# A change to a kernel

A Trainium2 kernel in Tile for eight cores. Each change is traced through the code before it is run; then its result is given, and at the end why.

## The inputs

From the reference program:

~~~python
kernel_name = 'mk_recurrent_d2_jaxref_r8_f7e1cc'
~~~

The reference program's inputs, by name, type and shape, before any split over the cores:

~~~text
L0_attn_x: bfloat16 [4, 256, 256]
L0_attn_Wq: bfloat16 [256, 256]
L0_attn_Wk: bfloat16 [256, 256]
L0_attn_Wv: bfloat16 [256, 256]
L0_attn_Wo: bfloat16 [256, 256]
L0_ffn_router_weight: bfloat16 [16, 256]
L0_ffn_router_bias: bfloat16 [16]
L0_ffn_gate_up_proj: bfloat16 [16, 256, 512]
L0_ffn_gate_up_proj_bias: bfloat16 [16, 512]
L0_ffn_down_proj: bfloat16 [16, 256, 256]
L0_ffn_down_proj_bias: bfloat16 [16, 256]
L1_attn_Wqk: bfloat16 [256, 256]
L1_attn_bqk: bfloat16 [256]
L1_attn_Wv: bfloat16 [256, 256]
L1_attn_bv: bfloat16 [256]
L1_attn_Wu: bfloat16 [256, 256]
L1_attn_bu: bfloat16 [256]
L1_attn_Wo: bfloat16 [256, 256]
L1_attn_bo: bfloat16 [256]
L1_attn_ln_g: bfloat16 [256]
L1_attn_ln_b: bfloat16 [256]
L1_ffn_router_w: bfloat16 [256, 32]
L1_ffn_w_gate: bfloat16 [32, 256, 96]
L1_ffn_w_up: bfloat16 [32, 256, 96]
L1_ffn_w_down: bfloat16 [32, 96, 256]
L1_ffn_ws_gate: bfloat16 [256, 512]
L1_ffn_ws_up: bfloat16 [256, 512]
L1_ffn_ws_down: bfloat16 [512, 256]
~~~

## The kernel

This version passes the check below.

~~~python
import numpy as np
import ml_dtypes
from concourse import mybir
import concourse.bass as bass
AF = mybir.ActivationFunctionType
AL = mybir.AluOpType
AX = mybir.AxisListType
ET = mybir.EngineType
BF = mybir.dt.bfloat16
F16 = mybir.dt.float16
F32 = mybir.dt.float32
NEG = -1.0e30
SILU_CAP = 11.914 / (1.0 + np.exp(-11.914))
def input_shard_spec():
    return {
        "L0_attn_x": (("core_a", "core_b"), None, None),
        "L0_ffn_gate_up_proj": ("hbm", None, None),
        "L0_ffn_gate_up_proj_bias": ("hbm", None),
        "L0_ffn_down_proj": ("hbm", None, None),
    }
def _tables():
    bf = ml_dtypes.bfloat16
    ident = np.eye(128)
    blk = (np.arange(128)[:, None] // 16 == np.arange(128)[None, :] // 16)
    t16 = np.concatenate([ident, blk], 1).astype(np.float16)
    swap = np.zeros((128, 128))
    e = np.arange(128)
    swap[(e // 16) * 16 + (e % 16 + 8) % 16, e] = 1.0
    ip = np.concatenate([ident, swap], 1).astype(bf)
    i = np.arange(128) % 8
    sign = np.where((np.arange(128) % 16) // 8 == 0, -1.0, 1.0)
    inv = 1.0 / 10000.0 ** (i / 8.0)
    colm = (np.arange(128)[:, None] // 16 % 2 == np.arange(2)[None, :]).astype(np.float64)
    csf = np.zeros((128, 514), np.float32)
    key = np.arange(256)
    ang = inv[:, None] * key[None, :]
    csf[:, 0:256] = np.cos(ang)
    csf[:, 256:512] = np.sin(ang) * sign[:, None]
    csf[:, 512:514] = colm
    msk = np.zeros((2, 128, 4, 128))
    sele = np.zeros((2, 128, 2, 128), np.float16)
    for p in range(2):
        q = 2 * np.arange(64) + p
        m = np.where(key[None, 0:128] <= q[:, None], 0.0, NEG)
        for g in range(4):
            for half in range(2):
                msk[p, 32 * g:32 * g + 32, half] = m[32 * half:32 * half + 32]
                for r in range(32):
                    msk[p, 32 * g + r, 2 + half, [32 * half + r, 64 + 32 * half + r]] = 1.0
                sele[p, 32 * g + 8 * p + 4 * half + g, half, :] = 1.0
    selm = np.zeros((128, 4, 128))
    for g in range(4):
        for j in range(4):
            selm[32 * g + j, j, :] = -1.0
    return t16, ip, csf, msk.astype(bf), sele, selm.astype(bf)
def kernel(tc, ins, outs):
    nc = tc.nc
    V, S, G, T, SP = nc.vector, nc.scalar, nc.gpsimd, nc.tensor, nc.sync
    t16_n, ip_n, csf_n, msk_n, sele_n, selm_n = _tables()
    t16_d = nc.inline_tensor(t16_n, name="t16")
    ip_d = nc.inline_tensor(ip_n, name="ip")
    csf_d = nc.inline_tensor(csf_n, name="csf")
    msk_d = nc.inline_tensor(msk_n, name="msk")
    sele_d = nc.inline_tensor(sele_n, name="sele")
    selm_d = nc.inline_tensor(selm_n, name="selm")
    pid = nc.partition_id()
    par = pid % 2
    rap = (pid + 1) % 2
    pair = (pid // 2) * 2
    mate = pair + rap
    with (
        tc.sbuf_pool(name="sb", bufs=1) as sb,
        tc.sbuf_pool(name="wk", bufs=3) as wk,
        tc.psum_pool(name="ps", bufs=1) as pp,
    ):
        def ps(tag, bufs, dt):
            return pp.tile([128, 512 if dt == F32 else 1024], dt, tag=tag, bufs=bufs, name="p" + tag)
        def pM(dt=F32):
            return ps("M", 7, dt)
        def pZ(dt=F32):
            return ps("Z", 1, dt)
        def st(shape, dt, name):
            return sb.tile(shape, dt, name=name)
        oth_all = st([128, 8, 256], BF, "oth_all")
        kv_all = st([128, 8, 256], BF, "kv_all")
        fin = st([128, 8, 256], BF, "fin")
        xt = st([128, 2, 256], BF, "xt")
        SP.dma_start(out=xt[:], in_=ins["L0_attn_x"][0].rearrange("(s p) d -> p s d", p=128))
        ip = st([128, 256], BF, "ip")
        S.dma_start(out=ip[:], in_=ip_d[:, :])
        idb = ip[:, 0:128]
        def wsq(name, eng=SP):
            t = st([128, 2, 256], BF, "w_" + name)
            eng.dma_start(out=t[:], in_=ins[name][:, :].rearrange("(c p) d -> p c d", p=128))
            return t
        wk_ = wsq("L0_attn_Wk")
        t16 = st([128, 256], F16, "t16")
        S.dma_start(out=t16[:], in_=t16_d[:, :])
        id16 = t16[:, 0:128]
        blk = t16[:, 128:256]
        wq_ = wsq("L0_attn_Wq")
        wr = st([16, 256], BF, "wr")
        S.dma_start(out=wr[:], in_=ins["L0_ffn_router_weight"][:, :])
        gub = st([8, 512], BF, "gub")
        S.dma_start(out=gub[:], in_=ins["L0_ffn_gate_up_proj_bias"][:, :])
        rb = st([128, 16], BF, "rb")
        V.memset(rb[:], 0.0)
        wgu = st([128, 8, 2, 512], BF, "wgu")
        wd = st([128, 8, 2, 256], BF, "wd")
        def ld_g(e):
            SP.dma_start(out=wgu[:, e], in_=ins["L0_ffn_gate_up_proj"][e].rearrange("(c p) f -> p c f", p=128))
        def ld_d(e):
            SP.dma_start(out=wd[:, e], in_=ins["L0_ffn_down_proj"][e].rearrange("(f p) h -> p f h", p=128))
        ld_g(0)
        SP.dma_start(out=rb[0:1, :], in_=ins["L0_ffn_router_bias"][:].unsqueeze(0))
        csf = st([128, 514], F32, "csf")
        SP.dma_start(out=csf[:], in_=csf_d[:, :])
        ld_g(1)
        ld_g(2)
        sele = st([128, 2, 128], F16, "sele")
        SP.dma_start(out=sele[:], in_=sele_d[bass.ds(par, 1), :, :, :].rearrange("a p e f -> p (a e) f"))
        ld_g(3)
        msk = st([128, 4, 128], BF, "msk")
        SP.dma_start(out=msk[:], in_=msk_d[bass.ds(par, 1), :, :, :].rearrange("a p e f -> p (a e) f"))
        ld_g(4)
        ld_g(5)
        wv_ = wsq("L0_attn_Wv")
        ld_d(0)
        ld_d(1)
        ld_g(6)
        ld_d(2)
        ld_d(3)
        ld_g(7)
        selm = st([128, 4, 128], BF, "selm")
        SP.dma_start(out=selm[:], in_=selm_d[:, :, :])
        for e in range(4, 8):
            ld_d(e)
        wo_ = wsq("L0_attn_Wo")
        db = st([16, 256], BF, "db")
        SP.dma_start(out=db[:], in_=ins["L0_ffn_down_proj_bias"][:, :])
        xo = st([128, 256], BF, "xo")
        SP.dma_start(out=xo[:], in_=ins["L0_attn_x"][0, bass.ds(par, 128, step=2), :])
        wqk1 = wsq("L1_attn_Wqk")
        wvu1 = st([128, 2, 512], BF, "wvu1")
        SP.dma_start(out=wvu1[:, :, 0:256], in_=ins["L1_attn_Wv"][:, :].rearrange("(c p) d -> p c d", p=128))
        SP.dma_start(out=wvu1[:, :, 256:512], in_=ins["L1_attn_Wu"][:, :].rearrange("(c p) d -> p c d", p=128))
        brow = st([128, 1024], BF, "brow")
        V.memset(brow[:], 0.0)
        for i, n in enumerate(["L1_attn_bqk", "L1_attn_bv", "L1_attn_bu", "L1_attn_bo"]):
            SP.dma_start(out=brow[0:1, 256 * i:256 * i + 256], in_=ins[n][:].unsqueeze(0))
        wr1 = st([128, 2, 32], BF, "wr1")
        SP.dma_start(out=wr1[:], in_=ins["L1_ffn_router_w"][:, :].rearrange("(c p) d -> p c d", p=128))
        wg1 = st([128, 16, 4, 96], BF, "wg1")
        wu1 = st([128, 16, 4, 96], BF, "wu1")
        wd1 = st([128, 24, 256], BF, "wd1")
        wgr = ins["L1_ffn_w_gate"][:, :, :].rearrange("(k u) (p c) i -> (u p) k (c i)", u=2, c=4)
        wur = ins["L1_ffn_w_up"][:, :, :].rearrange("(k u) (p c) i -> (u p) k (c i)", u=2, c=4)
        wdr = ins["L1_ffn_w_down"][:, :, :].rearrange("e i h -> (e i) h").rearrange("(f p) h -> p f h", p=128)
        wsg = st([128, 2, 512], BF, "wsg")
        wsu = st([128, 2, 512], BF, "wsu")
        lng = st([128, 256], BF, "lng")
        lnb = st([128, 256], BF, "lnb")
        def ld_gu(q):
            ks = slice(4 * q, 4 * q + 4)
            SP.dma_start(out=wg1[:, ks].rearrange("p k c i -> p k (c i)"), in_=wgr[:, ks])
            SP.dma_start(out=wu1[:, ks].rearrange("p k c i -> p k (c i)"), in_=wur[:, ks])
        def ld_dn(q):
            SP.dma_start(out=wd1[:, 6 * q:6 * q + 6], in_=wdr[:, 6 * q:6 * q + 6])
        ld_gu(0)
        SP.dma_start(out=wsg[:], in_=ins["L1_ffn_ws_gate"][:, :].rearrange("(c p) d -> p c d", p=128))
        SP.dma_start(out=wsu[:], in_=ins["L1_ffn_ws_up"][:, :].rearrange("(c p) d -> p c d", p=128))
        ld_gu(1)
        nhalf = st([128, 2], F32, "nhalf")
        G.memset(nhalf[:], -0.5)
        wrm = st([128, 512], BF, "wrm")
        G.memset(wrm[:], 0.0)
        onesb = st([128, 128], BF, "onesb")
        V.memset(onesb[:], 0.0)
        V.memset(onesb[0:1, :], 1.0)
        vv = st([128, 2, 256], F16, "vv")
        one16 = st([128, 32], F16, "one16")
        G.memset(one16[:], 1.0)
        with (
            tc.collective(replica_groups=[list(range(8))], shared_outs=[oth_all[:], kv_all[:], fin[:]], sems=6) as cc,
            tc.manual_schedule(engines={ET.PE, ET.Activation, ET.DVE, ET.SP}),
        ):
            sems = list(cc.sems)
            AG = dict(repeat="R p f -> S p R f")
            def xchg(i, out, in_):
                inc = cc.remote_dma_broadcast_einops(out, in_, remote_sem=sems[i], **AG)
                cc.wait_inc(sems[i], inc, acquire=[out])
            S.preload_act_table_set("silu_and_others")
            def warm(n, w=512):
                p_ = pM()
                for _ in range(n):
                    T.matmul(p_[:, 0:w], wrm[:, 0:128], wrm[:, 0:w], start=True, stop=True)
            warm(5)
            def ln_stats(src, n, name):
                stt_ = st([128, n, 6], F32, name + "s")
                mv = st([128, n, 2], F32, name + "mv")
                rs = st([128, n], F32, name + "rs")
                for t in range(n):
                    V.bn_stats(out=stt_[:, t], in_=src(t))
                for t in range(n):
                    V.bn_aggr(out=mv[:, t], in_=stt_[:, t])
                ve = st([128, n], F32, name + "ve")
                V.tensor_scalar(out=ve[:], in0=mv[:, :, 1], scalar1=1e-5, scalar2=None, op0=AL.add)
                G.tensor_tensor(out=rs[:], in0=ve[:], in1=nhalf[:, 0:n], op=AL.pow)
                return mv, rs
            mv, rs = ln_stats(lambda t: xt[:, t], 2, "ln0")
            xn = st([128, 2, 256], F16, "xn")
            for t in range(2):
                V.tensor_scalar(out=xn[:, t], in0=xt[:, t], scalar1=mv[:, t, 0:1], scalar2=rs[:, t:t + 1],
                                op0=AL.subtract, op1=AL.mult)
            def wT2(w, name):
                t = st([128, 2, 2, 2, 128], BF, name)
                ts = []
                for c in range(2):
                    p_ = pM()
                    for e in range(2):
                        T.matmul(p_[:, 256 * e:256 * e + 256], w[:, e, 128 * c:128 * c + 128], ip[:], start=True, stop=True)
                    ts.append(p_)
                def evac(c, on_act):
                    dst = t[:, c].rearrange("p a b k -> p (a b k)")
                    if on_act:
                        S.copy(dst, ts[c][:])
                    else:
                        V.tensor_copy(dst, ts[c][:])
                return t, evac
            wkT, ev_k = wT2(wk_, "wkT")
            pw = pM(BF)
            for c in range(2):
                T.transpose(pw[:, 16 * c:16 * c + 16], wr[:, 128 * c:128 * c + 128], idb[0:16, 0:16])
            ev_k(0, True)
            wrT = st([128, 2, 16], BF, "wrT")
            xT = st([128, 2, 256], F16, "xT")
            xnT = st([128, 2, 256], F16, "xnT")
            pxs = []
            for c in range(2):
                p_ = pM(F16)
                for t in range(2):
                    T.transpose(p_[:, 128 * t:128 * t + 128], xn[:, t, 128 * c:128 * c + 128], id16)
                pto = p_[:, 0:256].rearrange("p (i u) -> p i u", u=2)
                cp = S.copy if c else V.tensor_copy
                for o in range(2):
                    cp(xT[:, c, 128 * o:128 * o + 128].unsqueeze(2), pto[:, :, bass.ds(par if o == 0 else rap, 1)])
                pxs.append(p_)
            V.tensor_copy(wrT[:], pw[:, 0:32].rearrange("p (c e) -> p c e", c=2))
            for c in range(2):
                S.copy(xnT[:, c], pxs[c][:, 0:256])
            ev_k(1, True)
            wqT, ev_q = wT2(wq_, "wqT")
            def router_t(lg, n, nt, name):
                t8 = st([128, nt, 8], F32, name + "t8")
                for t in range(nt):
                    V.max(out=t8[:, t], in_=lg[:, t])
                nm = st([128, nt], F32, name + "nm")
                V.tensor_scalar(out=nm[:], in0=t8[:, :, 0], scalar1=-0.5, scalar2=None, op0=AL.mult)
                tnh = st([128, nt, n], F32, name + "th")
                for t in range(nt):
                    S.activation(out=tnh[:, t], in_=lg[:, t], func=AF.Tanh, scale=0.5, bias=nm[:, t:t + 1])
                return t8, tnh, st([128, nt, n], F32, name + "om")
            def router_e(tnh, om):
                V.tensor_scalar(out=om[:], in0=tnh[:], scalar1=-1.0, scalar2=1.0, op0=AL.mult, op1=AL.add)
                V.reciprocal(om[:], om[:])
                V.scalar_tensor_tensor(out=tnh[:], in0=tnh[:], scalar=1.0, in1=om[:], op0=AL.add, op1=AL.mult)
            def router_b(lg, t8, ex, n, nt, name, fac=None):
                me = st([128, nt, n], F32, name + "me")
                sm = st([128, nt], F32, name + "sm")
                for t in range(nt):
                    V.scalar_tensor_tensor(out=me[:, t], in0=lg[:, t], scalar=t8[:, t, 3:4], in1=ex[:, t], op0=AL.is_ge,
                                           op1=AL.mult, accum_out=sm[:, t:t + 1])
                rc = st([128, nt], F32, name + "rc")
                V.reciprocal(rc[:], sm[:])
                rep = 4 if n == 16 else 1
                o = st([128, nt, rep, 32], F16 if fac is None else F32, name + "o")
                if rep > 1:
                    G.memset(o[:], 0.0)
                for t in range(nt):
                    V.tensor_scalar(out=o[:, t, :, 0:n], in0=me[:, t].unsqueeze(1).broadcast_to([128, rep, n]),
                                    scalar1=rc[:, t:t + 1], scalar2=fac, op0=AL.mult, op1=AL.bypass if fac is None else AL.mult)
                return o
            lg = pM()
            lgv = lg[:, 0:32].rearrange("p (t e) -> p t e", t=2)
            for t in range(2):
                for c in range(2):
                    T.matmul(lgv[:, t], xT[:, c, 128 * t:128 * t + 128], wrT[:, c], start=(c == 0), stop=False)
                T.matmul(lgv[:, t], onesb[:], rb[:], start=False, stop=True)
            gubv = gub[:].rearrange("e (f k g) -> e f k g", f=2, g=2)
            for f in range(2):
                for g in range(2):
                    T.transpose(pw[:, 32 + 16 * f + 8 * g:40 + 16 * f + 8 * g], gubv[:, f, :, g], idb[0:8, 0:8])
            pgb = pw[:, 32:64].rearrange("p (f g e) -> p e f g", f=2, g=2)
            zz = pZ()
            hss = {}
            scb = st([128, 8, 256], F16, "scb")
            def moe_gu(e):
                pg, pu = pM(), pM()
                for dst, gu in ((pg, 0), (pu, 1)):
                    for f in range(2):
                        for c in range(2):
                            T.matmul(dst[:, 256 * f:256 * f + 256],
                                     wgu[:, e, c, 256 * f:256 * f + 256].rearrange("p (k g) -> p k g", g=2)[:, :, gu],
                                     xT[:, c], start=(c == 0), stop=(c == 1))
                return pg, pu
            gls, u1s = {}, {}
            def pair_tile(d, k, name):
                if k not in d:
                    d[k] = wk.tile([128, 2, 512], F16, name=name, bufs=3)
                return d[k]
            def moe_g(e, pg):
                gl = pair_tile(gls, e // 2, "gl")[:, e % 2]
                for f in range(2):
                    S.activation(out=gl[:, 256 * f:256 * f + 256], in_=pg[:, 256 * f:256 * f + 256], func=AF.Silu,
                                 scale=1.702, bias=gbs[:, e, f:f + 1])
            def moe_u(e, pu, on_act):
                u1 = pair_tile(u1s, e // 2, "u1")[:, e % 2]
                for f in range(2):
                    fs = slice(256 * f, 256 * f + 256)
                    if on_act:
                        S.activation(out=u1[:, fs], in_=pu[:, fs], func=AF.Identity, bias=ub[:, e, f:f + 1])
                    else:
                        V.tensor_scalar(out=u1[:, fs], in0=pu[:, fs], scalar1=ub[:, e, f:f + 1], scalar2=8.0, op0=AL.add, op1=AL.min)
            def moe_h(e0, n, pool_mul):
                es = slice(e0 % 2, e0 % 2 + n)
                u1, gl = u1s[e0 // 2][:, es], gls[e0 // 2][:, es]
                u2 = wk.tile([128, 2, 512], F16, name="u2", bufs=2)[:, 0:n]
                V.tensor_scalar(out=u2, in0=u1, scalar1=8.0, scalar2=-6.0, op0=AL.min, op1=AL.max)
                gm = wk.tile([128, 2, 512], F16, name="gm", bufs=2)[:, 0:n]
                V.tensor_scalar(out=gm, in0=gl, scalar1=float(SILU_CAP), scalar2=None, op0=AL.min)
                h = wk.tile([128, 2, 512], F16, name="h", bufs=3)[:, 0:n]
                V.tensor_tensor(out=h, in0=u2, in1=gm, op=AL.mult)
                if pool_mul is None:
                    return h
                moe_hs(e0, n, h, pool_mul)
            def moe_hs(e0, n, h, pool_mul):
                hs = st([128, n, 2, 256], F16, f"hs{e0}")
                (G if pool_mul else V).tensor_tensor(out=hs[:], in0=h.rearrange("p e (f t) -> p e f t", f=2),
                                                     in1=scb[:, e0:e0 + n].unsqueeze(2).broadcast_to([128, n, 2, 256]), op=AL.mult)
                for k in range(n):
                    hss[e0 + k] = hs[:, k]
            def moe_down(e, o, dst):
                for f in range(2):
                    T.matmul(dst[:, 0:256], hss[e][:, f, 128 * o:128 * o + 128], wd[:, e, f],
                             start=(e == 0 and f == 0), stop=(o == 1 and e == 7 and f == 1))
            cos, sin, colm = csf[:, 0:256], csf[:, 256:512], csf[:, 512:514]
            def proj(w, v, rhs, n, dst):
                for m in range(2):
                    for c in range(2):
                        T.matmul(dst[:, m], w[:, c, m, v], rhs(c), start=(c == 0), stop=(c == 1))
            t8, ex, omt = router_t(lgv, 16, 2, "r0")
            gbs = st([128, 8, 2], F32, "gbs")
            V.tensor_scalar(out=gbs[:], in0=pgb[:, :, :, 0], scalar1=1.702, scalar2=None, op0=AL.mult)
            ub = st([128, 8, 2], F32, "ub")
            V.tensor_scalar(out=ub[:], in0=pgb[:, :, :, 1], scalar1=1.0, scalar2=None, op0=AL.add)
            ev_q(0, False)
            ev_q(1, True)
            router_e(ex, omt)
            gu0 = moe_gu(0)
            ka, kb = pM(), pM()
            kav = ka[:].rearrange("p (m k) -> p m k", m=2)
            kbv = kb[:].rearrange("p (m k) -> p m k", m=2)
            proj(wkT, 0, lambda c: xnT[:, c], 256, kav)
            proj(wkT, 1, lambda c: xnT[:, c], 256, kbv)
            qab = pM()
            qav = qab[:].rearrange("p (v m k) -> p v m k", v=2, m=2)
            for v in range(2):
                proj(wqT, v, lambda c: xT[:, c, 0:128], 128, qav[:, v])
            gu1 = moe_gu(1)
            sc = router_b(lgv, t8, ex, 16, 2, "r0")
            pst = pM(F16)
            for t in range(2):
                T.transpose(pst[:, 128 * t:128 * t + 128], sc[:, t].rearrange("p g e -> p (g e)"), id16)
            kt1 = st([128, 2, 256], F32, "kt1")
            kt2 = st([128, 2, 256], F32, "kt2")
            V.tensor_tensor(out=kt1[:], in0=kav, in1=cos.unsqueeze(1).broadcast_to([128, 2, 256]), op=AL.mult)
            V.tensor_tensor(out=kt2[:], in0=kbv, in1=sin.unsqueeze(1).broadcast_to([128, 2, 256]), op=AL.mult)
            kT = st([128, 2, 256], F16, "kT")
            G.tensor_tensor(out=kT[:], in0=kt1[:], in1=kt2[:], op=AL.add)
            scT = st([128, 256], F16, "scT")
            V.tensor_copy(scT[:], pst[:, 0:256])
            cso = csf[:, 0:512].rearrange("p (v i u) -> p v i u", v=2, u=2)
            qt = st([128, 2, 2, 128], F32, "qt")
            for m in range(2):
                V.tensor_tensor(out=qt[:, :, m].unsqueeze(3), in0=qav[:, :, m].unsqueeze(3),
                                in1=cso[:, :, :, bass.ds(par, 1)], op=AL.mult)
            moe_g(0, gu0[0])
            moe_u(0, gu0[1], True)
            moe_g(1, gu1[0])
            moe_u(1, gu1[1], True)
            qT = st([128, 2, 128], F16, "qT")
            V.tensor_tensor(out=qT[:], in0=qt[:, 0], in1=qt[:, 1], op=AL.add)
            def score_bc(half, n_act):
                ts = [pM() for _ in range(4)]
                for g in range(4):
                    rows = slice(32 * g, 32 * g + 32)
                    T.matmul(ts[g][:, 0:256], sele[rows, half], scT[rows, :], start=True, stop=True)
                for g in range(n_act):
                    S.activation(out=scb[:, 4 * half + g], in_=ts[g][:, 0:256], func=AF.Copy, scale=1.0 / 1.702)
                return ts
            def score_ev(half, ts, gs):
                for g in gs:
                    V.tensor_scalar(out=scb[:, 4 * half + g], in0=ts[g][:, 0:256], scalar1=1.0 / 1.702, scalar2=None, op0=AL.mult)
            qbd = st([128, 2, 2, 2, 64], F16, "qbd")
            for j in range(2):
                V.tensor_scalar(out=qbd[:, :, :, j, :], in0=qT[:].rearrange("p c (s q) -> p s c q", s=2),
                                scalar1=colm[:, j:j + 1], scalar2=None, op0=AL.mult)
            mx = st([128, 128], BF, "mx")
            G.memset(mx[:], 0.0)
            def s_mm(slot, gs):
                nk = 128 * (slot + 1)
                ts = {g: pM() for g in gs}
                for c in range(2):
                    for g in gs:
                        rows = slice(32 * g, 32 * g + 32)
                        T.matmul(ts[g][:, nk * c:nk * c + nk], qbd[rows, slot, c].rearrange("p h q -> p (h q)"), kT[rows, c, 0:nk],
                                 start=(c == 0), stop=False)
                vs = {g: ts[g][:, 0:2 * nk].rearrange("p (c k) -> p c k", c=2) for g in gs}
                for half in range(2):
                    for g in gs:
                        rows = slice(32 * g, 32 * g + 32)
                        T.matmul(vs[g][:, :, nk - 128:nk], msk[rows, 2 + half], msk[rows, half:half + 1].broadcast_to([32, 2, 128]),
                                 start=False, stop=(half == 1))
                return vs
            def s_red(slot, vs, gs=None):
                for g in gs or vs:
                    v = vs[g]
                    V.tensor_reduce(out=mx[:, 32 * g + 2 * slot:32 * g + 2 * slot + 2], in_=v, axis=AX.X, op=AL.max)
            pts = {}
            def st_exp(slot):
                nt = slot + 1
                ts = [pM() for _ in range(4)]
                vs = [t[:, 0:256 * nt].rearrange("p (t c k) -> p t c k", t=nt, c=2) for t in ts]
                for kt in range(nt):
                    for c in range(2):
                        for g in range(4):
                            rows = slice(32 * g, 32 * g + 32)
                            T.matmul(vs[g][:, kt, c], kT[rows, c, 128 * kt:128 * kt + 128],
                                     qbd[rows, slot, c].rearrange("p h q -> p (h q)"), start=(kt == 0 and c == 0), stop=False)
                for c in range(2):
                    for g in range(4):
                        rows = slice(32 * g, 32 * g + 32)
                        T.matmul(vs[g][:, :, c], selm[rows, 2 * slot + c], mT[rows].unsqueeze(1).broadcast_to([32, nt, 128]),
                                 start=False, stop=False)
                for half in range(2):
                    for g in range(4):
                        rows = slice(32 * g, 32 * g + 32)
                        qs = slice(32 * half, 32 * half + 32)
                        T.matmul(vs[g][:, slot].rearrange("p c (h q) -> p (c h) q", q=64)[:, :, qs], msk[rows, half],
                                 msk[rows, 2 + half:3 + half, qs].broadcast_to([32, 4, 32]), start=False, stop=(half == 1))
                for g in range(4):
                    e_ = st([128, nt, 2, 2, 64], F16, f"pt{slot}{g}")
                    S.activation(out=e_[:].rearrange("p t c h q -> p (t c h q)"), in_=ts[g][:, 0:256 * nt], func=AF.Exp, scale=0.25)
                    pts[slot, g] = e_
            gu = moe_gu(2)
            moe_g(2, gu[0])
            moe_u(2, gu[1], True)
            score_bc(0, 4)
            gu = moe_gu(3)
            moe_h(0, 2, True)
            moe_g(3, gu[0])
            moe_u(3, gu[1], True)
            vs = s_mm(0, (0, 1, 2, 3))
            s_red(0, vs)
            gu = moe_gu(4)
            moe_g(4, gu[0])
            moe_u(4, gu[1], True)
            va = s_mm(1, (0, 1))
            moe_h(2, 2, True)
            s_red(1, va)
            vb = s_mm(1, (2, 3))
            s_red(1, vb)
            gu = moe_gu(5)
            moe_g(5, gu[0])
            moe_u(5, gu[1], True)
            wvp = pM()
            for c in range(2):
                for e in range(2):
                    T.matmul(wvp[:, 256 * c + 128 * e:256 * c + 128 * e + 128], wv_[:, e, 128 * c:128 * c + 128], idb, start=True, stop=True)
            wvT = st([128, 2, 256], BF, "wvT")
            S.copy(wvT[:].rearrange("p c e -> p (c e)"), wvp[:])
            moe_down(0, 1, zz)
            moe_down(1, 1, zz)
            gu = moe_gu(6)
            moe_g(6, gu[0])
            moe_u(6, gu[1], True)
            ts = score_bc(1, 1)
            score_ev(1, ts, (1,))
            pm = pM(BF)
            T.transpose(pm[:, 0:128], mx[:], idb)
            moe_h(4, 2, True)
            mT = st([128, 128], BF, "mT")
            V.tensor_copy(mT[:], pm[:, 0:128])
            score_ev(1, ts, (2, 3))
            gu = moe_gu(7)
            moe_g(7, gu[0])
            moe_u(7, gu[1], False)
            h6 = moe_h(6, 1, None)
            h7 = moe_h(7, 1, None)
            moe_hs(6, 1, h6, True)
            moe_hs(7, 1, h7, False)
            moe_down(2, 1, zz)
            moe_down(3, 1, zz)
            S.preload_act_table_set("natural_log_exp_and_others")
            st_exp(0)
            zown = pM()
            def own(a, b):
                for e in range(a, b):
                    moe_down(e, 0, zown)
            own(0, 4)
            st_exp(1)
            moe_down(4, 1, zz)
            moe_down(5, 1, zz)
            pv_ = pM()
            for t in range(2):
                for c in range(2):
                    T.matmul(pv_[:, 256 * t:256 * t + 256], xnT[:, c, 128 * t:128 * t + 128], wvT[:, c], start=(c == 0), stop=(c == 1))
            moe_down(6, 1, zz)
            moe_down(7, 1, zz)
            oth = st([128, 256], BF, "oth")
            V.tensor_copy(oth[:], zz[:, 0:256])
            xchg(0, oth_all[:], oth[:])
            V.tensor_copy(vv[:].rearrange("p t d -> p (t d)"), pv_[:])
            V.memset(wg1[:, 8, 0, 0:1], 0.0)
            ot = st([128, 2, 2, 2, 64], F16, "ot")
            def attn_mm(s_, lhs):
                dst = pM()
                for kt in range(s_ + 1):
                    for c in range(2):
                        for g in range(4):
                            T.matmul(dst[32 * g:32 * g + 32, 128 * c:128 * c + 128], lhs(kt, 128 * c + 32 * g),
                                     pts[s_, g][:, kt, c].rearrange("p h q -> p (h q)"),
                                     start=(kt == 0 and c == 0), stop=(kt == s_ and c == 1))
                return dst
            def attn_s(s_):
                return attn_mm(s_, lambda kt, f: one16[:])
            def attn_o(s_):
                return attn_mm(s_, lambda kt, f: vv[:, kt, f:f + 32])
            sms = [st([128, 256], F32, f"sms{s_}") for s_ in range(2)]
            def attn_ln(s_, asum):
                S.activation(out=sms[s_][:], in_=asum[:, 0:256], func=AF.Ln)
            def attn_rc(s_):
                S.activation(out=sms[s_][:], in_=sms[s_][:], func=AF.Exp, scale=-1.0)
            def attn_norm(s_, av):
                av4 = av[:, 0:256].rearrange("p (c h q) -> p c h q", c=2, h=2)
                sm4 = sms[s_][:].rearrange("p (c h q) -> p c h q", c=2, h=2)
                for j in range(2):
                    V.scalar_tensor_tensor(out=ot[:, :, j, s_, :], in0=av4[:, :, j], scalar=colm[:, j:j + 1], in1=sm4[:, :, j],
                                           op0=AL.mult, op1=AL.mult)
            wop = pM()
            for c in range(2):
                for e in range(2):
                    T.matmul(wop[:, 256 * c + 128 * e:256 * c + 128 * e + 128], wo_[:, e, 128 * c:128 * c + 128], idb, start=True, stop=True)
            as0 = attn_s(0)
            as1 = attn_s(1)
            attn_ln(0, as0)
            attn_rc(0)
            attn_ln(1, as1)
            attn_rc(1)
            own(4, 6)
            av0 = attn_o(0)
            av1 = attn_o(1)
            woT = st([128, 2, 256], BF, "woT")
            V.tensor_copy(woT[:].rearrange("p c e -> p (c e)"), wop[:])
            attn_norm(0, av0)
            attn_norm(1, av1)
            own(6, 8)
            T.matmul(zown[:, 0:256], scT[0:16, 0:128], db[:], start=False, stop=True)
            sps = pM()
            for i in range(4):
                j, c = i // 2, i % 2
                T.matmul(sps[:, 0:256], ot[:, c, j].rearrange("p s q -> p (s q)"), woT[:, c], start=(i == 0), stop=(i == 3))
            warm(6)
            pq, pvu = pM(), pM()
            T.matmul(pq[:, 0:256], onesb[:], brow[:, 0:256], start=True, stop=False)
            T.matmul(pvu[:], onesb[:], brow[:, 256:768], start=True, stop=False)
            zs = st([128, 1, 256], F32, "zs")
            V.tensor_tensor(out=zs[:], in0=zown[:, 0:256].unsqueeze(1), in1=oth_all[:, bass.ds(mate, 1), :], op=AL.add)
            th = st([128, 256], F32, "th")
            S.activation(out=th[:], in_=zs[:, 0], func=AF.Tanh, scale=0.5)
            w_ = st([128, 256], F32, "w_")
            V.tensor_tensor(out=w_[:], in0=zs[:, 0], in1=sps[:, 0:256], op=AL.mult)
            y = st([128, 256], F32, "y")
            V.scalar_tensor_tensor(out=y[:], in0=th[:], scalar=1.0, in1=w_[:], op0=AL.add, op1=AL.mult)
            x1 = st([128, 256], F32, "x1")
            xs = st([128, 1], F32, "xs")
            V.scalar_tensor_tensor(out=x1[:], in0=y[:], scalar=0.5, in1=xo[:], op0=AL.mult, op1=AL.add, accum_out=xs[:])
            ld_gu(2)
            ld_dn(0)
            ld_dn(1)
            ld_gu(3)
            ld_dn(2)
            wsd = st([128, 4, 256], BF, "wsd")
            SP.dma_start(out=wsd[:], in_=ins["L1_ffn_ws_down"][:, :].rearrange("(c p) d -> p c d", p=128))
            SP.dma_start(out=lng[:], in_=ins["L1_attn_ln_g"][:].unsqueeze(0).broadcast_to([128, 256]))
            SP.dma_start(out=lnb[:], in_=ins["L1_attn_ln_b"][:].unsqueeze(0).broadcast_to([128, 256]))
            wo1 = wsq("L1_attn_Wo")
            ld_dn(3)
            xc = st([128, 256], BF, "xc")
            V.scalar_tensor_tensor(out=xc[:], in0=xs[:].broadcast_to([128, 256]), scalar=-1.0 / 256, in1=x1[:], op0=AL.mult, op1=AL.add)
            px4 = pM(BF)
            xc4 = xc[:].rearrange("t (p c) -> t c p", c=4)
            for c in range(4):
                for u in range(2):
                    T.transpose(px4[64 * u:64 * u + 64, 128 * c:128 * c + 128], xc4[:, c, :], idb)
            x4 = [st([128, 2, 128], BF, f"x4{i}") for i in range(2)]
            st1 = st([128, 6], F32, "ln1s")
            V.bn_stats(out=st1[:], in_=x1[:])
            S.copy(x4[0][:].rearrange("p c q -> p (c q)"), px4[:, 0:256])
            S.copy(x4[1][:].rearrange("p c q -> p (c q)"), px4[:, 256:512])
            mv1 = st([128, 2], F32, "ln1mv")
            V.bn_aggr(out=mv1[:], in_=st1[:])
            ve1 = st([128, 1], F32, "ln1ve")
            V.tensor_scalar(out=ve1[:], in0=mv1[:, 1:2], scalar1=1e-5, scalar2=None, op0=AL.add)
            rs1 = st([128, 1], F32, "ln1rs")
            G.tensor_tensor(out=rs1[:], in0=ve1[:], in1=nhalf[:, 0:1], op=AL.pow)
            rsh = st([128, 1], F32, "ln1rh")
            G.tensor_scalar(out=rsh[:], in0=rs1[:], scalar1=0.5, scalar2=None, op0=AL.mult)
            xn1 = st([128, 256], F16, "xn1")
            V.tensor_scalar(out=xn1[:], in0=x1[:], scalar1=mv1[:, 0:1], scalar2=rs1[:, 0:1], op0=AL.subtract, op1=AL.mult)
            def m1_half(q, w):
                a, b = pM(), pM()
                for c in range(4):
                    for u, dst in ((0, a), (1, b)):
                        T.matmul(dst[:, 0:384].rearrange("p (k i) -> p k i", i=96), x4[c // 2][64 * u:64 * u + 64, c % 2],
                                 w[64 * u:64 * u + 64, 4 * q:4 * q + 4, c], start=(c == 0), stop=(c == 3))
                return a, b
            def m1_gu(q):
                return {"g": m1_half(q, wg1), "u": m1_half(q, wu1)}
            def m1_silu(t, us=(0, 1)):
                sg_ = []
                for u in us:
                    sgl = wk.tile([128, 384], BF, name="sgl", bufs=4)
                    S.activation(out=sgl[:], in_=t["g"][u][:, 0:384], func=AF.Silu, scale=rs1[:, 0:1])
                    sg_.append(sgl)
                return sg_
            g0 = {"g": m1_half(0, wg1)}
            th0 = []
            for u in range(2):
                t_ = (kt1, kt2)[u][:].rearrange("p m k -> p (m k)")[:, 0:384]
                S.activation(out=t_, in_=g0["g"][u][:, 0:384], func=AF.Tanh, scale=rsh[:, 0:1])
                th0.append(t_)
            px = pM(F16)
            for c in range(2):
                T.transpose(px[:, 128 * c:128 * c + 128], xn1[:, 128 * c:128 * c + 128], id16)
            mine1 = st([128, 2, 128], F16, "mine1")
            V.tensor_copy(mine1[:].rearrange("p c q -> p (c q)"), px[:, 0:256])
            g0["u"] = m1_half(0, wu1)
            for c in range(2):
                T.matmul(pq[:, 0:256], mine1[:, c], wqk1[:, c], start=False, stop=(c == 1))
            for c in range(2):
                T.matmul(pq[:, 256:288], mine1[:, c], wr1[:, c], start=(c == 0), stop=(c == 1))
            lg1 = pq[:, 256:288]
            for c in range(2):
                T.matmul(pvu[:], mine1[:, c], wvu1[:, c], start=False, stop=(c == 1))
            def m1_h(t, sg_, us=(0, 1)):
                hs_ = []
                for u in us:
                    h_ = wk.tile([128, 384], BF, name="h_", bufs=4)
                    V.tensor_tensor(out=h_[:], in0=sg_[u][:], in1=t["u"][u][:, 0:384], op=AL.mult)
                    hs_.append(h_)
                return hs_
            for u in range(2):
                V.scalar_tensor_tensor(out=th0[u], in0=th0[u], scalar=1.0, in1=g0["g"][u][:, 0:384], op0=AL.add, op1=AL.mult)
            t81 = st([128, 8], F32, "r1t8")
            V.max(out=t81[:], in_=lg1)
            eq = st([128, 256], F32, "eq")
            S.activation(out=eq[:], in_=pq[:, 0:256], func=AF.Exp)
            nm1 = st([128, 1], F32, "r1nm")
            V.tensor_scalar(out=nm1[:], in0=t81[:, 0:1], scalar1=-1.0, scalar2=None, op0=AL.mult)
            ex1 = st([128, 32], F32, "r1ex")
            S.activation(out=ex1[:], in_=lg1, func=AF.Exp, bias=nm1[:, 0:1])
            S.preload_act_table_set("silu_and_others")
            hs0 = [wk.tile([128, 384], BF, name="h_", bufs=4) for _ in range(2)]
            def h0(u):
                V.scalar_tensor_tensor(out=hs0[u][:], in0=th0[u], scalar=rsh[:, 0:1], in1=g0["u"][u][:, 0:384], op0=AL.mult, op1=AL.mult)
            h0(0)
            me1 = st([128, 32], F32, "r1me")
            sm1 = st([128, 1], F32, "r1sm")
            V.scalar_tensor_tensor(out=me1[:], in0=lg1, scalar=t81[:, 3:4], in1=ex1[:], op0=AL.is_ge, op1=AL.mult, accum_out=sm1[:])
            V.tensor_scalar(out=eq[:], in0=eq[:], scalar1=1.0, scalar2=-1.0, op0=AL.min, op1=AL.add)
            V.reciprocal(sm1[:], sm1[:])
            qk = st([128, 256], BF, "qk")
            V.scalar_tensor_tensor(out=qk[:], in0=pq[:, 0:256], scalar=0.0, in1=eq[:], op0=AL.max, op1=AL.add)
            cmb = st([128, 32], F32, "cmb")
            V.tensor_scalar(out=cmb[:], in0=me1[:], scalar1=sm1[:, 0:1], scalar2=rs1[:, 0:1], op0=AL.mult, op1=AL.mult)
            h0(1)
            vu = st([128, 512], BF, "vu")
            hw = st([128, 32, 96], BF, "hw")
            hT = st([128, 24, 128], BF, "hT")
            z1 = pZ()
            def m1_el(q, t, pool):
                m1_hw(q, m1_h(t, m1_silu(t)), pool)
            def m1_hw(q, hs_, pool):
                for u in range(2):
                    es = slice(8 * q + u, 8 * q + 8, 2)
                    (G if pool or u == 0 else V).tensor_tensor(out=hw[:, es], in0=hs_[u][:].rearrange("p (k i) -> p k i", i=96),
                                                     in1=cmb[:, es].unsqueeze(2).broadcast_to([128, 4, 96]), op=AL.mult)
            hwf = hw[:].rearrange("p e i -> p (e i)")
            def m1_tr(q, engs=(V, S)):
                for k, eng in enumerate(engs):
                    f0 = 6 * q + 3 * k
                    p_ = pM(BF)
                    for i in range(3):
                        T.transpose(p_[:, 128 * i:128 * i + 128], hwf[:, 128 * (f0 + i):128 * (f0 + i) + 128], idb)
                    dst = hT[:, f0:f0 + 3].rearrange("p f t -> p (f t)")
                    if eng is S:
                        S.copy(dst, p_[:, 0:384])
                    else:
                        V.tensor_copy(dst, p_[:, 0:384])
            def m1_down(f0, n):
                for f in range(f0, f0 + n):
                    T.matmul(z1[:, 0:256], hT[:, f], wd1[:, f], start=(f == 0), stop=(f == 23))
            g1_ = m1_gu(1)
            sg1 = m1_silu(g1_, (0,))
            S.activation(out=vu[:], in_=pvu[:], func=AF.Silu)
            sg1 += m1_silu(g1_, (1,))
            m1_hw(0, hs0, False)
            sg, su = pM(), pM()
            for dst, w in ((sg, wsg), (su, wsu)):
                for f in range(4):
                    for c in range(2):
                        T.matmul(dst[:, 128 * f:128 * f + 128], w[:, c, 128 * f:128 * f + 128], mine1[:, c], start=(c == 0), stop=(c == 1))
            sgs = st([128, 512], F32, "sgs")
            S.activation(out=sgs[:], in_=sg[:], func=AF.Silu)
            hs1 = m1_h(g1_, sg1, (0,))
            pkv = pM()
            for c in range(2):
                T.matmul(pkv[:, 128 * c:128 * c + 128], qk[:, 128 * c:128 * c + 128], vu[:, 128 * c:128 * c + 128], start=True, stop=True)
            kvm = st([128, 2, 128], BF, "kvm")
            V.tensor_tensor(out=kvm[:], in0=pkv[:, 0:256].rearrange("p (c k) -> p c k", c=2),
                            in1=blk.unsqueeze(1).broadcast_to([128, 2, 128]), op=AL.mult)
            xchg(1, kv_all[:], kvm[:].rearrange("p c q -> p (c q)"))
            hs1 += m1_h(g1_, sg1, (1,))
            m1_hw(1, hs1, True)
            pq1 = pM(BF)
            for c in range(2):
                T.transpose(pq1[:, 128 * c:128 * c + 128], qk[:, 128 * c:128 * c + 128], idb)
            qT1 = st([128, 2, 128], BF, "qT1")
            V.tensor_copy(qT1[:].rearrange("p c q -> p (c q)"), pq1[:, 0:256])
            m1_tr(0)
            hsh = st([128, 4, 128], BF, "hsh")
            V.tensor_tensor(out=hsh[:].rearrange("p f q -> p (f q)"), in0=sgs[:], in1=su[:], op=AL.mult)
            g2_ = m1_gu(2)
            m1_down(0, 6)
            m1_el(2, g2_, True)
            po = pM()
            for c in range(2):
                for i in range(2):
                    T.matmul(po[:, 128 * c:128 * c + 128], qT1[:, c], kv_all[:, bass.ds(pair + i, 1), 128 * c:128 * c + 128],
                             start=(i == 0), stop=(i == 1))
            m1_tr(1)
            mvo, rso = ln_stats(lambda t: po[:, 0:256], 1, "lno")
            gu_ = st([128, 256], BF, "gu_")
            V.tensor_tensor(out=gu_[:], in0=vu[:, 256:512], in1=lng[:], op=AL.mult)
            bu_ = st([128, 256], BF, "bu_")
            V.tensor_tensor(out=bu_[:], in0=vu[:, 256:512], in1=lnb[:], op=AL.mult)
            g3_ = m1_gu(3)
            on1 = st([128, 256], BF, "on1")
            V.tensor_scalar(out=on1[:], in0=po[:, 0:256], scalar1=mvo[:, 0, 0:1], scalar2=rso[:, 0:1], op0=AL.subtract, op1=AL.mult)
            m1_el(3, g3_, False)
            m1_tr(2, (S, S))
            o1a = st([128, 256], BF, "o1a")
            V.tensor_tensor(out=o1a[:], in0=on1[:], in1=gu_[:], op=AL.mult)
            m1_down(6, 6)
            for f in range(4):
                T.matmul(z1[:, 0:256], hsh[:, f], wsd[:, f], start=False, stop=False)
            m1_down(12, 3)
            o1 = st([128, 256], BF, "o1")
            V.tensor_tensor(out=o1[:], in0=o1a[:], in1=bu_[:], op=AL.add)
            m1_tr(3)
            po1 = pM(BF)
            for c in range(2):
                T.transpose(po1[:, 128 * c:128 * c + 128], o1[:, 128 * c:128 * c + 128], idb)
            o1T = st([128, 2, 128], BF, "o1T")
            V.tensor_copy(o1T[:].rearrange("p c q -> p (c q)"), po1[:, 0:256])
            m1_down(15, 9)
            ps1 = pM()
            for c in range(2):
                T.matmul(ps1[:, 0:256], o1T[:, c], wo1[:, c], start=(c == 0), stop=False)
            T.matmul(ps1[:, 0:256], onesb[:], brow[:, 768:1024], start=False, stop=True)
            g1 = st([128, 256], F32, "g1")
            S.activation(out=g1[:], in_=z1[:, 0:256], func=AF.Silu)
            y1 = st([128, 256], F32, "y1")
            V.tensor_tensor(out=y1[:], in0=g1[:], in1=ps1[:, 0:256], op=AL.mult)
            ob = st([128, 256], BF, "ob")
            V.tensor_tensor(out=ob[:], in0=y1[:], in1=x1[:], op=AL.add)
            for hh in range(4):
                xchg(2 + hh, fin[32 * hh:32 * hh + 32], ob[32 * hh:32 * hh + 32])
            ov = outs[0][:, :, :].rearrange("b (p u) d -> p b (u d)", u=2)
            fv = fin[:].rearrange("p (b u) d -> p b (u d)", u=2)
            for hh in range(4):
                hs_ = slice(32 * hh, 32 * hh + 32)
                (SP, S)[hh % 2].dma_start(out=ov[hs_], in_=fv[hs_])
~~~

## The check

Each version is built for the chip and then run in the instruction-level simulator with its race detector on. The run must end, and the outputs must be finite and agree with the reference within bounds. A version can fail by a data race, a semaphore race, a deadlock, NaN or inf, wrong values, a read of memory that it has not written, or a refusal by the build. The simulator fills memory that was never written with NaN and refuses most reads of bytes that still belong to an earlier tile. Tile gives a tile its slot at its first write; tiles of one tag take their slots in the order in which the code first writes them, while other ready work may be reordered; a deadlock over slots is found when the kernel is built. The race detector takes semaphore waits and drains, with what follows from them, as order. Queue order serves between TensorE's matmuls and transposes, except in the row-tile case below; on another engine it does not order a compute instruction's write after an earlier compute instruction's read, whatever the distance. It also counts as data races, when nothing orders them, two engines on one PSUM bank and 32-partition quadrant, reads included; two matmuls from different row tiles of one tiling mode into one bank and quadrant; and two Pool instructions in which different Q7 cores both read or both write the same 16 partitions, the cores being counted from each operand's start partition. A wait on an engine's compute instruction covers its earlier compute instructions. Most reads of SBUF or PSUM bytes last written under another tensor's name are refused, padding included.

## Change 1, to the kernel above

~~~diff
--- before.py
+++ after.py
@@ -326,13 +326,31 @@
                 u1, gl = u1s[e0 // 2][:, es], gls[e0 // 2][:, es]
                 u2 = wk.tile([128, 2, 512], F16, name="u2", bufs=2)[:, 0:n]
                 V.tensor_scalar(out=u2, in0=u1, scalar1=8.0, scalar2=-6.0, op0=AL.min, op1=AL.max)
-                gm = wk.tile([128, 2, 512], F16, name="gm", bufs=2)[:, 0:n]
+                gm = wk.tile([128, 2, 512], F16, name="gm", bufs=1)[:, 0:n]
                 V.tensor_scalar(out=gm, in0=gl, scalar1=float(SILU_CAP), scalar2=None, op0=AL.min)
-                h = wk.tile([128, 2, 512], F16, name="h", bufs=3)[:, 0:n]
+                h = wk.tile([128, 2, 512], F16, name="h", bufs=1)[:, 0:n]
                 V.tensor_tensor(out=h, in0=u2, in1=gm, op=AL.mult)
                 if pool_mul is None:
                     return h
                 moe_hs(e0, n, h, pool_mul)
+            parts = {}
+            def moe_ha(e0, n):
+                es = slice(e0 % 2, e0 % 2 + n)
+                u1, gl = u1s[e0 // 2][:, es], gls[e0 // 2][:, es]
+                gs = wk.tile([128, 2, 512], F16, name="gs", bufs=2)[:, 0:n]
+                for k in range(n):
+                    G.scalar_tensor_tensor(out=gs[:, k].rearrange("p (f t) -> p f t", f=2), in0=gl[:, k].rearrange("p (f t) -> p f t", f=2),
+                                           scalar=float(SILU_CAP), in1=scb[:, e0 + k].unsqueeze(1).broadcast_to([128, 2, 256]),
+                                           op0=AL.min, op1=AL.mult)
+                u2 = wk.tile([128, 2, 512], F16, name="u2", bufs=2)[:, 0:n]
+                V.tensor_scalar(out=u2, in0=u1, scalar1=8.0, scalar2=-6.0, op0=AL.min, op1=AL.max)
+                parts[e0] = (u2, gs)
+            def moe_hb(e0, n):
+                u2, gs = parts[e0]
+                hs = st([128, n, 2, 256], F16, f"hs{e0}")
+                V.tensor_tensor(out=hs[:].rearrange("p e f t -> p e (f t)"), in0=u2, in1=gs, op=AL.mult)
+                for k in range(n):
+                    hss[e0 + k] = hs[:, k]
             def moe_hs(e0, n, h, pool_mul):
                 hs = st([128, n, 2, 256], F16, f"hs{e0}")
                 (G if pool_mul else V).tensor_tensor(out=hs[:], in0=h.rearrange("p e (f t) -> p e f t", f=2),
@@ -457,7 +475,7 @@
             moe_u(2, gu[1], True)
             score_bc(0, 4)
             gu = moe_gu(3)
-            moe_h(0, 2, True)
+            moe_ha(0, 2)
             moe_g(3, gu[0])
             moe_u(3, gu[1], True)
             vs = s_mm(0, (0, 1, 2, 3))
@@ -466,13 +484,15 @@
             moe_g(4, gu[0])
             moe_u(4, gu[1], True)
             va = s_mm(1, (0, 1))
-            moe_h(2, 2, True)
+            moe_ha(2, 2)
             s_red(1, va)
+            moe_hb(0, 2)
             vb = s_mm(1, (2, 3))
             s_red(1, vb)
             gu = moe_gu(5)
             moe_g(5, gu[0])
             moe_u(5, gu[1], True)
+            moe_hb(2, 2)
             wvp = pM()
             for c in range(2):
                 for e in range(2):
@@ -488,16 +508,17 @@
             score_ev(1, ts, (1,))
             pm = pM(BF)
             T.transpose(pm[:, 0:128], mx[:], idb)
-            moe_h(4, 2, True)
+            moe_ha(4, 2)
             mT = st([128, 128], BF, "mT")
             V.tensor_copy(mT[:], pm[:, 0:128])
             score_ev(1, ts, (2, 3))
             gu = moe_gu(7)
             moe_g(7, gu[0])
             moe_u(7, gu[1], False)
-            h6 = moe_h(6, 1, None)
+            moe_ha(6, 1)
+            moe_hb(4, 2)
             h7 = moe_h(7, 1, None)
-            moe_hs(6, 1, h6, True)
+            moe_hb(6, 1)
             moe_hs(7, 1, h7, False)
             moe_down(2, 1, zz)
             moe_down(3, 1, zz)
~~~

### Trace

1. The diff hunk by hunk, without judgement.
   - Hunk 1 sets `gm` to `bufs=1` and `h` to `bufs=1`. It adds `parts`, `moe_ha` (a Pool `scalar_tensor_tensor` into new tag `gs`, bufs=2, and a DVE clamp into `u2`) and `moe_hb` (a DVE multiply into `hs{e0}`).
   - Hunk 2 turns `moe_h(0, 2, True)` into `moe_ha(0, 2)`.
   - Hunk 3 turns `moe_h(2, 2, True)` into `moe_ha(2, 2)`, and puts `moe_hb(0, 2)` after `s_red(1, va)` and `moe_hb(2, 2)` after `moe_u(5, ...)`.
   - Hunk 4 turns `moe_h(4, 2, True)` into `moe_ha(4, 2)`. `h6` becomes `moe_ha(6, 1)`, then `moe_hb(4, 2)`, `moe_h(7, 1, None)`, `moe_hb(6, 1)` and the unchanged `moe_hs(7, 1, h7, False)`.
   - No PSUM tile and no semaphore is named in the new functions.

2. Who still uses `gm` and `h`? After the diff the only `moe_h` call is `h7 = moe_h(7, 1, None)`. One `gm` tile and one `h` tile are therefore ever written, and a single slot has no second tenant. `h7` is written by the DVE multiply and read by `moe_hs(7, 1, h7, False)`, also on DVE. The cut from 2 and 3 slots to 1 creates no wait.

3. `u2`, two slots, five tiles, all written and read on DVE, whose order is fixed by the manual schedule. The DVE sequence is:
   - write #0 (ha0, slot 0), write #1 (ha2, slot 1), read #0 (hb0), read #1 (hb2);
   - write #2 (ha4, slot 0), write #3 (ha6, slot 1), read #2 (hb4);
   - write #4 (h7, slot 0), read #4, read #3 (hb6).

   Does any write need a release that comes later in the queue? #2 needs hb0, #3 needs hb2 and #4 needs hb4, and each is earlier. Had `moe_h(7)` come before `moe_hb(4, 2)`, #4 would have waited behind itself; the printed order is `moe_hb(4, 2)` first. The tight pair is hb4 reading slot 0 and the next instruction overwriting it on the same engine. Queue order alone would not satisfy the detector, but the tile release depends on all accessors, and Tile generates the wait from it.

4. `gs`, two slots, four tiles, written on Pool and read on DVE. #0 is ha0, #1 is ha2, #2 is ha4 reusing slot 0 after hb0, and #3 is ha6 reusing slot 1 after hb2. Pool is not in `engines={ET.PE, ET.Activation, ET.DVE, ET.SP}`, so Tile may move Pool work, but the first writes of one tag keep code order. The releasing reads, hb0 and hb2, stand before `moe_ha(4, 2)` in the code and wait on nothing from ha4 or ha6. No cycle passes through `gs`.

5. `gl` and `u1`, three slots for pairs 0 to 3. Pair 3 is first written by `moe_g(6, ...)` and `moe_u(6, ...)` and needs pair 0 free. Pair 0's readers are the Pool instructions of ha0 (`gl`) and the DVE clamp of ha0 (`u1`). Both come from code before `moe_gu(4)`. The Pool readers need only `gl` 0 and 1 and `scb` 0 and 1. ACT's wait before expert 6 is met by earlier work.

6. Can DVE, now waiting on Pool in mid-stream, block what Pool needs?
   - hb0 waits for Pool ha0, which needs `moe_g(0)`, `moe_g(1)` and `score_bc(0, 4)` on ACT, all earlier.
   - hb2 needs `moe_g(2)`, `moe_g(3)` and `scb` 2 and 3, from the same `score_bc(0, 4)`.
   - hb4 needs `moe_g(4)`, `moe_g(5)`, `scb[4]` from ACT (`score_bc(1, 1)`) and `scb[5]` from DVE (`score_ev(1, ts, (1,))`), which is ahead of hb4 on DVE.
   - hb6 needs `moe_g(6)` and `scb[6]`, from `score_ev(1, ts, (2, 3))`, also ahead.

   The M-tag PSUM readers keep their relative order, so a late hb0 delays `s_red(1, vb)` but does not invert a release. Every edge runs forward in code order.

7. Are the consumers' names filled before use? `moe_down(0, 1, zz)` and `moe_down(1, 1, zz)` come after `wvp`, and `hss[0]` and `hss[1]` are set in `moe_hb(0, 2)` before that. `moe_down(2)` and `(3)` come after `moe_hb(2, 2)`. Experts 4 to 7 are filled before `own(4, 6)` and `moe_down(4, 1, zz)`. The `st` names hs0, hs2, hs4, hs6 and hs7 each occur once.

8. Do the values hold? Before: hs = (clamp(u1) · min(gl, CAP)) · scb. After: `gs` = min(gl, CAP) · scb by `op0=AL.min, op1=AL.mult`, then hs = clamp(u1) · `gs`. The product is the same; only the fp16 rounding point moves. `scb` is a score over 1.702, at most about 0.59, so `gs` stays below about 7 and nothing overflows.
   - For e0 = 4, k = 1 the factor is `scb[:, 5]` and the `gl` half is 1 of pair 2, which matches.
   - For e0 = 6, n = 1, `es` is slice(0, 1) and k = 0 only.
   - For e = 7, `es` is slice(1, 2), as before.

9. Shapes. `gl[:, k]` is [128, 512], rearranged to [128, 2, 256]. `in1` is `scb[:, e0 + k]`, [128, 256], unsqueezed and broadcast to [128, 2, 256]. `out` is [128, 2, 256]. In `moe_hb`, `hs` viewed as "p e (f t)" is [128, n, 512], equal to `u2` and `gs`. With n = 1 only `[:, 0:1]` of `gs` and `u2` is written, and only that is read.

10. Is the Pool instruction legal? All its operands (`gl`, `scb`, `gs`) are in SBUF, so the Trainium skill's ban on GpSimd touching PSUM is not met. The scalar is an immediate and each operand has two free dimensions. The Trainium skill does not say whether Pool takes `scalar_tensor_tensor`; the passing code shows Pool with `tensor_tensor` (`AL.pow` too) and `tensor_scalar` only. This stays a residual risk, not a finding.

11. Pool neighbours. Every operand starts at partition 0, so core k serves partitions 16k to 16k+15 in all of them, and no two cores read or write the same 16 partitions. The two trips k = 0 and 1 write disjoint halves of `gs`. Pool no longer reads `h`. DVE's read of `gs` after Pool's write is a cross-engine dependency for which Tile emits the wait. All start quadrants are 0, so the DVE quadrant hang is out.

12. Space. `gs` adds 2 × 2 KiB per partition, `gm` gives back 2 KiB and `h` 4 KiB. Usage falls by 2 KiB.

13. Weighing. No race, cycle, stale read or value change was found. The riskiest new access is DVE's `u2` write in `moe_h(7, 1, None)` over the slot just read by `moe_hb(4, 2)`; the line `moe_hb(4, 2)` standing before it closes it. What is left is a refusal of the Pool `scalar_tensor_tensor` by the build, ranked first among the remaining risks. The forecast is that the version will pass.

Verdict before the run: it passes the check (chance of passing: 80 in 100).

### Result

The version was refused by the build.

~~~text
ValueError: I-410: Engine Pool is invalid for TensorScalarPtr instruction. Must be DVE. A scalar_tensor_tensor runs only on the Vector engine (DVE), and the compiler refuses the program. Use nc.vector.scalar_tensor_tensor
~~~

## Trying a fix

Steps 10 and 13 name it, as a risk: I-410 refuses the TensorScalarPtr that `G.scalar_tensor_tensor` in `moe_ha` makes on Pool; no other `G` line calls it. A repair must keep `gs` on Pool through forms step 10 lists: a `tensor_scalar` min, then a `tensor_tensor` product.

~~~diff
--- before.py
+++ after.py
@@ -339,8 +339,7 @@
                 u1, gl = u1s[e0 // 2][:, es], gls[e0 // 2][:, es]
                 gs = wk.tile([128, 2, 512], F16, name="gs", bufs=2)[:, 0:n]
-                for k in range(n):
-                    G.scalar_tensor_tensor(out=gs[:, k].rearrange("p (f t) -> p f t", f=2), in0=gl[:, k].rearrange("p (f t) -> p f t", f=2),
-                                           scalar=float(SILU_CAP), in1=scb[:, e0 + k].unsqueeze(1).broadcast_to([128, 2, 256]),
-                                           op0=AL.min, op1=AL.mult)
+                G.tensor_scalar(out=gs, in0=gl, scalar1=float(SILU_CAP), scalar2=None, op0=AL.min)
+                gs4 = gs.rearrange("p e (f t) -> p e f t", f=2)
+                G.tensor_tensor(out=gs4, in0=gs4, in1=scb[:, e0:e0 + n].unsqueeze(2).broadcast_to([128, n, 2, 256]), op=AL.mult)
                 u2 = wk.tile([128, 2, 512], F16, name="u2", bufs=2)[:, 0:n]
                 V.tensor_scalar(out=u2, in0=u1, scalar1=8.0, scalar2=-6.0, op0=AL.min, op1=AL.max)
~~~

Both instructions are of kinds Pool already runs here, and the product has the shape of the one in `moe_hs`. All operands start at partition 0 in SBUF, Tile orders the in-place product after the clamp, and the slot order and space stay as traced. The clamp is now rounded to fp16 as in `gm` before. Open risks are `AL.min` on Pool, which no passing line shows, and a second fault hidden by the build refusal; both look small. Chance of passing: 85 in 100.

The patched version passed the check.

The run confirms that the build takes both Pool instructions, `AL.min` included, and that the check finds nothing further; the patched version was not run on a chip. The patch cures the fault and keeps `gs` on Pool and the split into `moe_ha` and `moe_hb`. It gives up the fused form and the trip per expert: for a pair, the clamp waits for both `gl` halves and the product for both `scb` slices. The "must" in the try holds only for a repair that keeps this work on Pool: the message itself names the other way, `nc.vector.scalar_tensor_tensor`, which was not run.

## Why change 1 failed

The deciding rule comes from the build's message: a `scalar_tensor_tensor` is accepted on the Vector engine alone, whatever its operands or its place in the schedule. Before the change these lines were safe because the cap was applied by `V.tensor_scalar(out=gm, ...)` and the product with `scb` in `moe_hs` was a plain `tensor_tensor`, a form that Pool takes.

On a chip. The build refuses this version, so no program exists and nothing reaches a chip.

The trace in hindsight. Step 10 named the right question and weighed it too low. It noted that Pool in the passing code runs "`tensor_tensor` (`AL.pow` too) and `tensor_scalar` only", then filed the point as "a residual risk, not a finding", and the forecast stayed at a pass. Steps 8, 9 and 11 checked the arithmetic, shapes and core map of an instruction whose engine had not been established.

The printed kernel gave a hint: every `scalar_tensor_tensor` in it, from `router_e` to `qk`, is issued on `V`, while `G` issues `memset`, `tensor_tensor` and `tensor_scalar`. The list in step 10, with its "only", leaves out `memset`, which does not change the point. The hint is not proof, but the change was the first to put that operation on Pool, so the question carried more weight than step 13 gave it.

The refused version never ran, so its slot orders and waits were not tested. The patched version keeps the order of the `u2` and `gs` tiles from steps 3 and 4 and passes, which agrees with those steps. The recount of step 12 holds: 4 KiB added, 6 KiB given back, and the patch adds no tile.

To carry over. When a change moves an operation to an engine that issues it nowhere else in the kernel, settle whether that engine accepts the instruction before checking slots, shapes or values. `scalar_tensor_tensor` is refused on Pool and must be issued on the Vector engine; on Pool this change's min and product can be written as a `tensor_scalar` followed by a `tensor_tensor`, with the value between them rounded to the dtype of the tile that holds it.
